# A change to a kernel

A Trainium2 kernel in raw Bass. Each change is traced through the code before it is run; then its result is given, and at the end why.

## The inputs

From the reference program:

~~~python
kernel_name = 'mk_decoder_postln_d2_seqx_r8_53abc7'
~~~

The reference program's inputs, by name, type and shape:

~~~text
x: float32 [32, 64, 256]
ctx_2048: float32 [32, 64, 256]
L0_attn_Wq: float32 [256, 256]
L0_attn_Wk: float32 [256, 256]
L0_attn_Wv: float32 [256, 256]
L0_attn_Wo: float32 [256, 256]
L0_attn_gamma: float32 [16]
L0_attn_beta: float32 [16]
L0_xattn_q_w: float32 [256, 256]
L0_xattn_q_b: float32 [256]
L0_xattn_k_w: float32 [256, 256]
L0_xattn_k_b: float32 [256]
L0_xattn_v_w: float32 [256, 256]
L0_xattn_v_b: float32 [256]
L0_xattn_k_img_w: float32 [256, 256]
L0_xattn_k_img_b: float32 [256]
L0_xattn_v_img_w: float32 [256, 256]
L0_xattn_v_img_b: float32 [256]
L0_xattn_o_w: float32 [256, 256]
L0_xattn_o_b: float32 [256]
L0_xattn_norm_q_w: float32 [256]
L0_xattn_norm_k_w: float32 [256]
L0_xattn_norm_k_img_w: float32 [256]
L0_ffn_Wg: float32 [16, 256]
L0_ffn_W1: float32 [16, 176, 256]
L0_ffn_W3: float32 [16, 176, 256]
L0_ffn_W2: float32 [16, 256, 176]
L0_ffn_Ws1: float32 [352, 256]
L0_ffn_Ws3: float32 [352, 256]
L0_ffn_Ws2: float32 [256, 352]
L1_attn_Wq: float32 [256, 256]
L1_attn_Wk: float32 [256, 64]
L1_attn_Wv: float32 [256, 64]
L1_attn_Wo: float32 [256, 256]
L1_xattn_Wq: float32 [256, 256]
L1_xattn_Wk: float32 [256, 256]
L1_xattn_Wv: float32 [256, 256]
L1_ffn_rw1: float32 [256, 128]
L1_ffn_rw2: float32 [128, 8]
L1_ffn_w1: float32 [8, 256, 1024]
L1_ffn_b1: float32 [8, 1024]
L1_ffn_w2: float32 [8, 1024, 256]
L1_ffn_b2: float32 [8, 256]
~~~

## The kernel

This version passes the check below. Parts that the changes do not touch are left out, as marked.

~~~python
import concourse.bass as bass
from concourse import mybir
from contextlib import ExitStack
import numpy as np
F32 = mybir.dt.float32
U32 = mybir.dt.uint32
ACT = mybir.ActivationFunctionType
ALU = mybir.AluOpType
AX = mybir.AxisListType.X
BATCH, SEQ, DIM = 32, 64, 256
TOKENS = BATCH * SEQ
P = 128
TILES = TOKENS // P
TG = 4
GROUPS = TILES // TG
GTOK = TG * P
KC = DIM // P
PER = P // SEQ
GSEQ = TG * PER
# ... lines 20 to 23 left out
H16, D16 = 16, 16
# ... lines 25 to 27 left out
class Event:
    def __init__(self, es, nc, name, per, primed=False, step=1, continues=None):
        self.per, self.step, self.primed = per, step, primed
        if continues is None:
            self.sem, self.base = es.enter_context(nc.semaphore(name)), 0
        else:
            assert not primed and not continues.primed and not continues.base
            self.sem, self.base = continues.sem, GROUPS * continues.per * continues.step
    def prime(self, engine):
        engine.sem_inc(self.sem, self.per * self.step)
    def at(self, g, k):
        return g * (self.per * self.step) + (k + 1 + (self.per if self.primed else 0)) * self.step + self.base
class Chain:
    def __init__(self, es, nc, name, per):
        self.sem, self.per, self.k = es.enter_context(nc.semaphore(name)), per, 0
# ... lines 43 to 48 left out
class Steps:
    def __init__(self, sem, k=0):
        self.sem, self.k = sem, k
    def __call__(self, engine, instruction):
        self.k += 1
        instruction.then_inc(self.sem, 1)
        engine.wait_ge(self.sem, self.k)
    def link(self, engine, _, instruction):
        self(engine, instruction)
class Ring:
    def __init__(self, banks, full, emptied, uses):
        self.banks, self.full, self.emptied, self.uses = banks, full, emptied, uses
        self.at = {name: i for i, (name, _) in enumerate(uses)}
        self.next = 0
        assert len(uses) % 2 == 0 and len(self.at) == len(uses) == full.per
    def bank(self, name):
        return self.banks[self.at[name] % 2]
    def rank(self, i):
        return sum(e == self.uses[i][1] for _, e in self.uses[:i])
    def before_fill(self, pe, g, name):
        i = self.at[name]
        assert i == self.next, (name, i, self.next)
        self.next += 1
        e = self.emptied[self.uses[i - 2][1]]
        if i >= 2:
            pe.wait_ge(e.sem, e.at(g, self.rank(i - 2)))
        else:
            pe.wait_ge(e.sem, e.at(g, self.rank(len(self.uses) + i - 2) - e.per))
    def begin(self, name):
        self.next = self.at[name] if name else 0
    def skip(self, engine, count, g, first, end):
# ... lines 80 to 85 stand in the diff
    def wait_filled_before(self, engine, g, name):
        engine.wait_ge(self.full.sem, self.full.at(g, self.at[name] - self.full.per))
    def wait_emptied_before(self, engine, g, name):
        i = self.at[name]
        e = self.emptied[self.uses[i][1]]
        engine.wait_ge(e.sem, e.at(g, self.rank(i) - e.per))
    def wait_full(self, engine, g, name):
        engine.wait_ge(self.full.sem, self.full.at(g, self.at[name]))
    def wait_emptied(self, engine, g, name):
        i = self.at[name]
        e = self.emptied[self.uses[i][1]]
        engine.wait_ge(e.sem, e.at(g, self.rank(i)))
def settle(engine, passed):
    engine.sem_inc(passed, 1)
def heads(ap, h):
    return ap.rearrange("p (h d) -> p h d", h=h)
# ... lines 102 to 104 left out
    last = max(lag for _, lag in stages)
# ... lines 106 to 111 left out
        self.fillers = {}
# ... lines 113 to 129 left out
    def names(self):
        out = []
        for s in range(TG + self.lag + 2):
            out += self.fillers.get(s, [])
            out += [(self.x + n, s - self.lag - k) for n, k in (("otr", 1), ("out", 2)) if 0 <= s - self.lag - k < TG]
        return out
def core_pe(nc, pe, g, c, ring, still, masked, S, OB, weights, turned, values, O, OT, ident, out_product,
            fill=None):
    hc = c.h // KC
    for step in range(TG + c.lag + 2):
# ... lines 140 to 188 left out
        if 0 <= step - c.lag - 1 < TG:
# ... lines 190 to 195 left out
            last.then_inc(ring.full.sem, 1)
        if 0 <= step - c.lag - 2 < TG:
# ... lines 198 to 200 left out
            out_product(ring.bank((c.x + "out", t)), t).then_inc(ring.full.sem, 1)
# ... lines 202 to 217 left out
def core_turned_output(nc, act, g, c, t, ring, OT):
# ... lines 219 to 227 left out
    nc.scalar.activation(dst, src, ACT.Copy).then_inc(ring.emptied["A"].sem, 1)
# ... lines 229 to 238 left out
def masks_dve(nc, g, dst, src, hm, c):
    for b in range(c.nb):
        mask_bank(nc, False, dst, src, hm, c, b, range(DVE_MASKS)).then_inc(c.masked.sem, 1)
def masks_act(nc, act, g, ring, last_turned, dst, src, hm, c):
    ring.wait_emptied(act, g, last_turned)
    for b in range(c.nb):
        mask_bank(nc, True, dst, src, hm, c, b, range(DVE_MASKS, 8)).then_inc(c.masked_act.sem, 1)
class Norm:
    def __init__(self, es, nc, fx, x, continues=None):
        self.fx = fx
# ... lines 249 to 259 left out
    def root(self, nc, pool, g, t, mv, rs, neghalf, chain, of=0):
# ... lines 261 to 268 left out
def softmax_scores(nc, dve, g, c, t, S, W, mx, chain, cneg):
    for b in range(2):
        u = 2 * t + b
        dve.wait_ge(c.s_full.sem, c.s_full.at(g, u))
        src, dst = heads(S[u % 4][:], 8), W[:, t % 2, 8 * b:8 * b + 8, :]
        top = mx[:, t, 8 * b:8 * b + 8]
        if cneg is not None:
            chain.link(dve, g, nc.vector.tensor_tensor(dst, src, cneg[:].unsqueeze(1).broadcast_to([P, 8, SEQ]),
                                                       ALU.add))
            src = dst
# ... lines 279 to 285 stand in the diff
                act.wait_ge(c.s_used.sem, c.s_used.at(g, 2 * step + b))
                part = W[:, step % 2, 8 * b:8 * b + 8, :]
                nc.scalar.activation(part, part, ACT.Exp, scale=scale).then_inc(c.p_ready.sem, 1)
        for name in c.fillers.get(step, []):
            empty(*name)
        if 0 <= step - 1 < TG:
            for b in range(2):
                u = 2 * (step - 1) + b
                act.wait_ge(c.pt_full.sem, c.pt_full.at(g, u))
                nc.scalar.activation(WT[:, (step - 1) % 2, 4 * b:4 * b + 4, :],
                                     S[u % 4][:].rearrange("p (j q) -> p j q", j=4),
# ... lines 297 to 302 stand in the diff
                         ACT.Copy).then_inc(ring.emptied["A"].sem, 1)
def turn(nc, pe, g, ring, name, sources, ident):
    for m, src in enumerate(sources):
        last = nc.tensor.transpose(ring.bank(name)[:, m * P:(m + 1) * P], src, ident[:])
    last.then_inc(ring.full.sem, 1)
# ... lines 308 to 310 left out
        last = nc.tensor.matmul(dst, stills[i], movings[i], start=i == 0, stop=i == n - 1)
# ... lines 312 to 314 left out
def layer0(nc, es, io, fx):
    PJ, SB, OB = fx.PJ, fx.SB, fx.OB
    la = Core(es, nc, "la_", H16, D16, True, True)
    xa = Core(es, nc, "xa_", H16, D16, False, True)
# ... lines 319 to 335 stand in the diff
    emptied = {k: ev("emptied" + k, sum(e == k for _, e in uses), True) for k in "AD"}
    ring = Ring(PJ, full, emptied, uses)
    fold = es.enter_context(nc.semaphore("l0_fold"))
    folded = es.enter_context(nc.semaphore("l0_folded"))
# ... lines 340 to 342 left out
    ld_x, ld_xt, ld_c = ev("ld_x", 1, step=16), ev("ld_xt", 1, step=16), ev("ld_c", 1, step=16)
    sq = ev("sq", TG)
    ss = ev("ss", 1)
    root = ev("root", 1)
    qn = ev("qn", TG)
    ssk, ssq = ev("ssk", TG), ev("ssq", TG)
# ... lines 349 to 352 left out
    fx.norms = (ln1, ln2)
    dve_chain = Chain(es, nc, "l0_dve_chain", 33)
    pool_chain = Chain(es, nc, "l0_pool_chain", 4 * TG)
    WLOADS, NLOADS = 4 * 16, 13 * 16
    with ExitStack() as mem:
        def sb(name, shape):
            return mem.enter_context(nc.sbuf_tensor("l0_" + name, shape, F32))
        wqk, wv = sb("wqk", [P, KC, 2 * DIM]), sb("wv", [P, KC, DIM])
        wo, wg = sb("wo", [P, KC, DIM]), sb("wg", [P, KC, E0])
        xwq, xwk, xwv, xwo = (sb("xw" + n, [P, KC, DIM]) for n in "qkvo")
        centre, gcentre = sb("centre", [P, P]), sb("gcentre", [P, P])
        gb, betab, cb = sb("gb", [P, 2]), sb("betab", [P, P]), sb("cb", [P, P])
        qb, kb, vb, ob = sb("qb", [P, DIM]), sb("kb", [P, DIM]), sb("vb", [P, P]), sb("ob", [P, DIM])
        nq, nk = sb("nq", [P, DIM]), sb("nk", [P, DIM])
        XIN, XTIN, CT = sb("XIN", [P, TG, DIM]), sb("XTIN", [P, KC, GTOK]), sb("CT", [P, KC, GTOK])
        X, XT = sb("X", [P, TG, DIM]), sb("XT", [P, KC, GTOK])
        QB, QN = sb("QB", [P, TG, 2 * DIM]), sb("QN", [P, TG, 2 * DIM])
        wnat = QN[:].rearrange("p (n m) o -> p n m o", n=2)[:, :, :, 0:DIM]
        QB2 = sb("QB2", [P, TG, 2 * DIM])
# ... lines 372 to 378 stand in the diff
        s1, s2 = sb("s1", [P, 2 * TG]), sb("s2", [P, 2 * TG])
        st, mv, rs = sb("st", [P, TG, 6]), sb("mv", [P, TG, 2]), sb("rs", [P, TG])
        den, mx = sb("den", [P, TG, H16]), sb("mx", [P, TG, H16])
# ... lines 382 to 388 left out
        with nc.Block() as block:
            @block.sync
            def _(sp):
# ... lines 392 to 400 left out
                def load(g, again):
                    if again:
                        ring.wait_filled_before(sp, g - 1, ("la_v", TG - 1))
                    sp.dma_start(XTIN[:], io["xT"][:, bass.ds(g * GTOK, GTOK)].rearrange(
                        "(m p) t -> p m t", p=P)).then_inc(ld_xt.sem, 16)
                    if again:
                        ring.wait_filled_before(sp, g, ("xa_v", TG - 1))
                    sp.dma_start(CT[:], io["cT"][:, bass.ds(g * GTOK, GTOK)].rearrange(
                        "(m p) t -> p m t", p=P)).then_inc(ld_c.sem, 16)
                    if again:
                        ring.wait_emptied_before(sp, g, ("la_out", TG - 1))
# ... lines 412 to 422 left out
            def _(pool):
                nc.gpsimd.memset(V[:], 0.0)
                nc.gpsimd.memset(V2[:], 0.0).then_inc(zeroed, 1)
                pool.wait_ge(zeroed, 1)
                for a in range(2):
                    half = slice(a * SEQ, (a + 1) * SEQ)
# ... lines 429 to 432 left out
                def roots(g, t, sums, src, dst, done, chain, at):
                    pool.wait_ge(sums.sem, sums.at(g, t))
                    settle(pool, fx.pool_passed)
                    chain.link(pool, at, nc.gpsimd.tensor_scalar(dst, src, 1.0 / DIM, EPS_RMS, ALU.mult, ALU.add))
                    nc.gpsimd.tensor_tensor(dst, dst, fx.neghalf[:, 0:1], ALU.pow).then_inc(done.sem, 1)
# ... lines 438 to 440 left out
                def group(g):
                    for t in range(TG):
                        ln1.root(nc, pool, g, t, mv, rs, fx.neghalf, pool_chain)
                    for t in range(TG):
                        roots(g, t, ssq, s1[:, TG + t:TG + t + 1], s2[:, TG + t:TG + t + 1], qr, pool_chain, g)
                    for t in range(TG):
                        ln2.root(nc, pool, g, t, mv, rs, fx.neghalf, pool_chain)
# ... lines 448 to 453 left out
                group(GROUPS - 1)
            @block.scalar
            def _(act):
# ... lines 457 to 485 stand in the diff
                                act.wait_ge(la.s_used.sem, la.s_used.at(g, step * la.nb + b))
                                part = W[:, step % 2, 8 * b:8 * b + 8, :]
                                nc.scalar.activation(part, part, ACT.Square, scale=0.25).then_inc(la.p_ready.sem, 1)
                        for name, t in la.fillers.get(step, []):
                            if name == "xa_trk":
                                turned(nc, act, g, ring, (name, t), QKT2[:, KC:2 * KC, t * P:(t + 1) * P], KC)
                        if 0 <= step - la.lag - 1 < TG:
                            core_turned_output(nc, act, g, la, step - la.lag - 1, ring, OT)
                    for n, t in xq_steps:
                        if n == "xa_xtr":
                            turned(nc, act, g, ring, (n, t), XT[:, :, t * P:(t + 1) * P], KC)
                        elif n == "xa_q":
                            ring.wait_emptied(act, g, (n, t))
                            nc.scalar.activation(SQ[:, t, 0:DIM], QB2[:, t, 0:DIM], ACT.Square,
                                                 accum_out=s1[:, TG + t:TG + t + 1]).then_inc(ssq.sem, 1)
# ... lines 501 to 507 stand in the diff
                            turned(nc, act, g, ring, (n, t), XT[:, :, t * P:(t + 1) * P], KC)
                    act.wait_ge(ln2.done.sem, ln2.done.at(g, TG - 1))
# ... lines 510 to 524 stand in the diff
            def _(dve):
                dve.wait_ge(fx.ready, fx.READY)
                dve.wait_ge(ld_w, WLOADS)
                nc.vector.tensor_scalar(gcentre[:], centre[:], gb[:, 0:1], None, ALU.mult)
                nc.vector.tensor_scalar(betab[:], fx.ones[:], gb[:, 1:2], None, ALU.mult).then_inc(folded, 1)
                dve.wait_ge(fold, 1)
                nc.vector.tensor_copy(cb[:], OB[0][:, 0:P])
                for n in range(2):
                    for m in range(KC):
                        last = nc.vector.tensor_copy(
                            wqk[:, m, n * DIM:(n + 1) * DIM], SB[2 * n + m][:, 0:DIM])
                last.then_inc(folded, 1)
# ... lines 537 to 566 stand in the diff
                                                ALU.add).then_inc(emptied["D"].sem, 1)
                        ring.wait_emptied(dve, g, (name, t))
# ... lines 569 to 576 stand in the diff
                                u = step * la.nb + b
                                dve.wait_ge(la.s_full.sem, la.s_full.at(g, u))
                                nc.vector.tensor_tensor(W[:, step % 2, 8 * b:8 * b + 8, :], heads(SB[u % 4][:], 8),
                                                        fx.cmask[:].unsqueeze(1).broadcast_to([P, 8, SEQ]),
                                                        ALU.mult).then_inc(la.s_used.sem, 1)
                        for name, t in la.fillers.get(step, []):
                            bank = ring.bank((name, t))
                            if name == "xa_v":
                                ring.wait_full(dve, g, (name, t))
                                for a in range(2):
                                    half = slice(a * SEQ, (a + 1) * SEQ)
# ... lines 588 to 591 left out
                                last.then_inc(emptied["D"].sem, 1)
# ... lines 593 to 608 left out
                    for n, t in xq_steps:
                        if n == "xa_q":
                            ring.wait_full(dve, g, (n, t))
                            nc.vector.tensor_tensor(QB2[:, t, 0:DIM], ring.bank((n, t))[:, 0:DIM], qb[:],
                                                    ALU.add).then_inc(emptied["D"].sem, 1)
                            if t == 0:
                                ring.wait_emptied(dve, g, ("xa_trk", TG - 1))
                            some_masks(KM, QKT2[:, KC:2 * KC], xa, t, range(DVE_MASKS), False)
                        elif n == "xa_trq":
                            dve.wait_ge(qr.sem, qr.at(g, t))
                            nc.vector.scalar_tensor_tensor(out=QB2[:, t, 0:DIM], in0=QB2[:, t, 0:DIM],
                                                           scalar=s2[:, TG + t:TG + t + 1], in1=nq[:],
                                                           op0=ALU.mult, op1=ALU.mult).then_inc(qn2.sem, 1)
# ... lines 622 to 627 stand in the diff
                            t = step - xa.lag - 2
# ... lines 629 to 651 stand in the diff
                pe.wait_ge(fx.ready, fx.READY)
                pe.wait_ge(ld_w, WLOADS)
                pe.wait_ge(folded, 1)
                nc.tensor.matmul(OB[0][:, 0:P], betab[:], centre[:], start=True, stop=True)
# ... lines 656 to 661 left out
                last.then_inc(fold, 1)
                pe.wait_ge(folded, 2)
                pe.wait_ge(ld_n, NLOADS)
                def project(g, name, t, x, w):
# ... lines 666 to 686 stand in the diff
                            pe.wait_ge(kn2.sem, kn2.at(g, t))
                            return turn(nc, pe, g, ring, (name, t),
                                        [QB2[:, t, DIM + m * P:DIM + (m + 1) * P] for m in range(KC)], fx.ident)
                        bank = ring.bank((name, t))
                        for s in range(PER):
                            tok = slice(t * P + s * SEQ, t * P + (s + 1) * SEQ)
                            for a in range(2):
                                last = product(nc, bank[a * SEQ:(a + 1) * SEQ, s * P:(s + 1) * P],
                                               [CT[:, m, tok] for m in range(KC)],
                                               [xwv[:, m, a * P:(a + 1) * P] for m in range(KC)])
                        last.then_inc(full.sem, 1)
                    def out_la(bank, t):
                        return product(nc, bank[:, 0:DIM], chunks(OT, t), [wo[:, m, :] for m in range(KC)])
                    core_pe(nc, pe, g, la, ring, QKT[:, KC:2 * KC], QM, SB, OB, W, None, V, O, OT, fx.ident, out_la,
                            context)
                    for n, t in xq_steps:
                        if n == "xa_q":
                            ring.before_fill(pe, g, (n, t))
                            ring.wait_emptied(pe, g, ("xa_xtr", t))
                            dst = ring.bank((n, t))[:, 0:DIM]
                            product(nc, dst, chunks(XT, t), [xwq[:, m, :] for m in range(KC)]).then_inc(full.sem, 1)
                        else:
                            ring.before_fill(pe, g, (n, t))
                            if n == "xa_xtr":
                                pe.wait_ge(ln1.done.sem, ln1.done.at(g, t))
                                src = X
                            else:
                                pe.wait_ge(qn2.sem, qn2.at(g, t))
# ... lines 715 to 723 stand in the diff
                        if n == "r_xtr":
                            pe.wait_ge(ln2.done.sem, ln2.done.at(g, t))
                            turn(nc, pe, g, ring, (n, t), [X[:, t, m * P:(m + 1) * P] for m in range(KC)], fx.ident)
                        else:
# ... lines 728 to 744 stand in the diff
    def __init__(self, es, nc, mem, kept, x, e, k, groups, slot_tiles, first_tile,
                 row_shift):
        self.e, self.k, self.groups, self.slot_tiles, self.first_tile = e, k, groups, slot_tiles, first_tile
        self.row_shift = row_shift
        sb = lambda n, shape, dt=F32: mem.enter_context(nc.sbuf_tensor(x + n, shape, dt))
# ... lines 750 to 767 left out
        sem = lambda n: es.enter_context(nc.semaphore(x + n))
# ... lines 769 to 771 left out
        self.steps = Steps(sem("steps"))
# ... lines 773 to 869 left out
def tile_pipeline(engine, step, n, split=0, at_split=None):
# ... lines 871 to 882 left out
def moe0(nc, es, io, fx):
# ... lines 884 to 886 left out
    with ExitStack() as mem:
        def sb(name, shape, dt=F32):
            return mem.enter_context(nc.sbuf_tensor("m0_" + name, shape, dt))
        def sem(name):
            return es.enter_context(nc.semaphore("m0_" + name))
# ... lines 892 to 908 left out
        with nc.Block() as block:
            @block.sync
            def _(sp):
# ... lines 912 to 938 left out
            def _(pool):
# ... lines 940 to 948 left out
            def _(act):
                r.on_act(nc, act)
                def rows(j, b):
                    act.wait_ge(t_full, j + 5)
                    nc.scalar.activation(XGT[:, b % 2, :], BT[b % 2][:, 0:KC * P], ACT.Copy).then_inc(t_used, 1)
# ... lines 954 to 975 left out
            def _(dve):
# ... lines 977 to 994 left out
            def _(pe):
# ... lines 996 to 1043 left out
def layer1(nc, es, io, fx):
    PJ, SB, OB = fx.PJ, fx.SB, fx.OB
# ... lines 1046 to 1048 left out
    xq_steps = staggered(("xb_xtr", 0), ("xb_q", 1))
    engine_of = {"xb_out": "D", "sa_out": "D", "r1_logit": "D"}
    sa.fillers = {i: [(n, t), (n, t + 1)] for i, (n, t) in enumerate((n, t) for n in ("xb_k", "xb_v") for t in (0, 2))}
# ... lines 1052 to 1056 left out
    uses = [(n, engine_of.get(n[0], "A")) for n in names]
    def ev(name, per, primed=False, step=1):
        return Event(es, nc, "l1_" + name, per, primed, step)
    full = ev("full", len(uses), True)
    emptied = {k: ev("emptied" + k, sum(e == k for _, e in uses), True) for k in "AD"}
    ring = Ring(PJ, full, emptied, uses)
    zeroed = es.enter_context(nc.semaphore("l1_zeroed"))
    ld_n = es.enter_context(nc.semaphore("l1_ld_n"))
    ld_c = ev("ld_c", 1, step=16)
# ... lines 1066 to 1070 left out
    kn, qn = ev("kn", TG), ev("qn", TG)
    kept_x = ev("kept_x", 1, True, 16)
    ln0, (ln1, ln2) = Norm(es, nc, fx, "l1n0_"), (Norm(es, nc, fx, None, n) for n in fx.norms)
    dve_chain = Chain(es, nc, "l1_dve_chain", 6 + 3 * TG + 2 + 2 * 2 * TG + 2 * TG - 1)
# ... lines 1075 to 1077 left out
    with ExitStack() as mem:
        def sb(name, shape, dt=F32):
            return mem.enter_context(nc.sbuf_tensor("l1_" + name, shape, dt))
        wq, wk, wv, wo = sb("wq", [P, KC, DIM]), sb("wk", [P, KC, DIM]), sb("wv", [P, KC, SEQ]), sb("wo", [P, KC, DIM])
        xwq, xwkv = sb("xwq", [P, KC, DIM]), sb("xwkv", [P, KC, 2 * DIM])
        rw1, rw2 = sb("rw1", [P, KC, P]), sb("rw2", [P, E1])
        XIN, SH, GA = sb("XIN", [P, TG, DIM]), sb("SH", [P, SHARED, TG, DIM]), sb("GA", [P, TG, TOP0, DIM])
        slots, weight = sb("slots", [P, TG, TOP0], U32), sb("weight", [P, TG, TOP0])
        CT, X, XT = sb("CT", [P, KC, GTOK]), sb("X", [P, TG, DIM]), sb("XT", [P, KC, GTOK])
        QKT, KN, QN = sb("QKT", [P, 2 * KC, GTOK]), sb("KN", [P, TG, DIM]), sb("QN", [P, TG, DIM])
        KT, QT = sb("KT", [P, KC, GTOK]), sb("QT", [P, KC, GTOK])
        SQK = QN
        QM = sb("QM", [P, KC, GSEQ, 16, SEQ])
        KM = QM[:].rearrange("p m s h q -> p (m s h q)")[:, 0:KC * GSEQ * 8 * SEQ].rearrange(
            "p (m s h q) -> p m s h q", m=KC, s=GSEQ, h=8)
        W, WT = sb("W", [P, 2, H32, SEQ]), sb("WT", [P, 2, H16 // 2, P])
        VS, VX = sb("VS", [P, TG, PER, 8, 2 * 17]), sb("VX", [P, TG, H32, 2 * 9])
        O, OT, HR = sb("O", [P, 2, DIM]), sb("OT", [P, KC, GTOK]), sb("HR", [P, GTOK])
        SS, R = sb("SS", [P, 2, TG, H32]), sb("R", [P, 2, TG, H32])
# ... lines 1097 to 1100 left out
        SQ = WT[:].rearrange("p a j q -> p (a j q)")[:, 0:TG * DIM].rearrange("p (t o) -> p t o", t=TG)
        WS = W[:, :, 0:H16, :]
        with nc.Block() as block:
            @block.sync
            def _(sp):
# ... lines 1106 to 1118 left out
            def _(pool):
# ... lines 1120 to 1122 left out
                for a in range(2):
                    half = slice(a * SEQ, (a + 1) * SEQ)
# ... lines 1125 to 1159 left out
            def _(act):
# ... lines 1161 to 1163 left out
                with act.Fori(0, GROUPS) as g:
# ... lines 1165 to 1168 left out
                        nc.scalar.activation(squares[:, t, :], src, ACT.Square).then_inc(emptied["A"].sem, 1)
                    def empty(name, t):
# ... lines 1171 to 1173 left out
                        for s in range(PER):
                            half = slice(s * SEQ, (s + 1) * SEQ)
                            last = nc.scalar.activation(VX[half, t, :, s * 9:s * 9 + 8],
                                                        heads(ring.bank((name, t))[half, 0:DIM], H32), ACT.Copy)
                        last.then_inc(emptied["A"].sem, 1)
# ... lines 1179 to 1184 left out
                                                 ACT.Copy).then_inc(emptied["A"].sem, 1)
                    masks_act(nc, act, g, ring, ("sa_k", KC - 1), KM, QKT[:, KC:2 * KC], fx.hm16, sa)
                    for t in range(TG):
                        name = ("sa_v", t)
                        ring.wait_full(act, g, name)
                        for a in range(2):
                            half = slice(a * SEQ, (a + 1) * SEQ)
# ... lines 1192 to 1195 left out
                        last.then_inc(emptied["A"].sem, 1)
# ... lines 1197 to 1203 left out
                    nc.scalar.activation(R[:], SS[:], ACT.Sqrt, bias=fx.epsrms[:, 0:1],
                                         scale=1.0 / D32).then_inc(root.sem, 1)
# ... lines 1206 to 1255 left out
                        nc.vector.tensor_tensor(x, y, x, ALU.add).then_inc(emptied["D"].sem, 1)
# ... lines 1257 to 1304 left out
                                            1.0, None, ALU.mult).then_inc(emptied["D"].sem, 1)
# ... lines 1306 to 1375 left out
def moe1(nc, es, io, fx):
# ... lines 1377 to 1379 left out
    with ExitStack() as kept:
        def keep(name, shape):
            return kept.enter_context(nc.sbuf_tensor("m1_" + name, shape, F32))
        def sem(name):
            return es.enter_context(nc.semaphore("m1_" + name))
        AC, ZB = keep("AC", [P, TILES, E2]), keep("ZB", [P, DIM])
        z_done = sem("z_done")
        with ExitStack() as mem:
            def sb(name, shape):
                return mem.enter_context(nc.sbuf_tensor("m1_" + name, shape, F32))
# ... lines 1390 to 1587 left out
        PAIRS, AHEAD = TILES // 2, 4
# ... lines 1589 to 1597 left out
        with ExitStack() as mem:
            def sb(name, shape):
                return mem.enter_context(nc.sbuf_tensor("fin_" + name, shape, F32))
            X, GA = sb("X", [P, TILES, DIM]), sb("GA", [P, TILES, TOP1, DIM])
# ... lines 1602 to 1679 left out
def decoder(nc, io, stages=3):
    es = ExitStack()
    with es:
        fx = Fixed()
        def sb(name, shape):
            return es.enter_context(nc.sbuf_tensor(name, shape, F32))
        banks = [es.enter_context(nc.psum_tensor(f"bank{i}", [P, 512], F32)) for i in range(8)]
        fx.PJ, fx.SB, fx.OB = banks[0:2], banks[2:6], banks[6:8]
        fx.ident, fx.ones = sb("ident", [P, P]), sb("ones", [P, P])
        fx.cmask = sb("cmask", [P, SEQ])
        fx.cneg = sb("cneg", [P, SEQ])
        fx.hm16 = sb("hm16", [P, 8])
        fx.hm8 = sb("hm8", [P, 16])
        fx.neghalf, fx.epsln, fx.epsrms = sb("neghalf", [P, 1]), sb("epsln", [P, 1]), sb("epsrms", [P, 1])
        fx.NS0 = -(-((TOKENS * TOP0 + E0 * (P - 1)) // P) // 4) * 4
        fx.NS1 = -(-((TOKENS * TOP1 + E1 * (P - 1)) // P) // 4) * 4
        rows = SHARED * TOKENS + fx.NS0 * P
        fx.xs, fx.ys = (nc.dram_tensor(n, (rows, DIM), F32).ap() for n in ("xs", "ys"))
        fx.xs1, fx.ys1 = (nc.dram_tensor(n, (rows, DIM), F32).ap() for n, rows in
                          (("xs1", TOKENS + fx.NS1 * P), ("ys1", fx.NS1 * P)))
        fx.tri = sb("tri", [P, NGRP, NGRP])
        fx.last_first = sb("last_first", [P, E0])
        fx.before = sb("before", [P, P])
        fx.thresholds = sb("thresholds", [P, TILES])
        fx.tile_row = sb("tile_row", [P, fx.NS0])
        fx.zeros = sb("zeros", [P, DIM])
        fx.slots_zeroed = es.enter_context(nc.semaphore("slots_zeroed"))
        fx.slots_zeroed1 = es.enter_context(nc.semaphore("slots_zeroed1"))
        fx.LG, fx.LG1 = sb("LG", [P, TILES, E0]), sb("LG1", [P, TILES, E1])
        (fx.pos0, fx.wt0), (fx.pos1, fx.wt1) = (
            (es.enter_context(nc.sbuf_tensor(n + "pos", [P, TILES, k], U32)), sb(n + "wt", [P, TILES, k]))
            for n, k in (("r0_", TOP0), ("r1_", TOP1)))
        fx.ready = es.enter_context(nc.semaphore("constants"))
        fx.READY = 15 * 16
        fx.dve_passed, fx.pool_passed = (es.enter_context(nc.semaphore(n)) for n in ("dve_passed", "pool_passed"))
# ... lines 1715 to 1779 left out
    both = [np.concatenate([a["L0_ffn_" + n], a["L0_ffn_" + m].reshape(SHARED, I0, DIM)]) for n, m in
            (("W1", "Ws1"), ("W3", "Ws3"))]
# ... lines 1782 to 1805 left out
~~~

## The check

Each version is built for the chip and then run in the instruction-level simulator with its race detector on. The run must end, and the outputs must be finite and agree with the reference within bounds. A version can fail by a data race, a semaphore race, a deadlock, NaN or inf, wrong values, a read of memory that it has not written, or a refusal by the build. The simulator fills memory that was never written with NaN and refuses most reads of bytes that still belong to an earlier tile.

## Change 1, to the kernel above

~~~diff
--- before.py
+++ after.py
@@ -80,6 +80,8 @@
         a, b = self.at[first] if first else 0, self.at[end] if end else len(self.uses)
         before, n = (sum(count is self.full or self.emptied[e] is count for _, e in part)
                      for part in (self.uses[:a], self.uses[a:b]))
+        if n == 0:
+            return
         if a:
             engine.wait_ge(count.sem, count.at(g, before - 1))
         engine.sem_inc(count.sem, n)
@@ -279,7 +281,7 @@
         chain.link(dve, g, nc.vector.tensor_reduce(top, src, AX, ALU.max))
         nc.vector.tensor_tensor(dst, src, top.unsqueeze(2).broadcast_to([P, 8, SEQ]),
                                 ALU.subtract).then_inc(c.s_used.sem, 1)
-def softmax_act(nc, act, g, c, ring, S, W, WT, OT, scale, empty=None):
+def softmax_act(nc, act, g, c, ring, S, W, WT, OT, scale, empty=None, each=None):
     for step in range(TG + c.lag + 1):
         if step < TG:
             for b in range(2):
@@ -297,6 +299,8 @@
                                      ACT.Copy).then_inc(c.pt_used.sem, 1)
         if 0 <= step - c.lag - 1 < TG:
             core_turned_output(nc, act, g, c, step - c.lag - 1, ring, OT)
+        if each is not None:
+            each(step)
 def turned(nc, act, g, ring, name, dst, n):
     ring.wait_full(act, g, name)
     nc.scalar.activation(dst, ring.bank(name)[:, 0:n * P].rearrange("p (m q) -> p m q", m=n),
@@ -319,17 +323,15 @@
     xq_steps = staggered(("xa_xtr", 0), ("xa_q", 1), ("xa_trq", 3))
     fx.linear_core, fx.softmax_core = la, xa
     rt_steps = staggered(("r_xtr", 0), ("r_logit", 1))
-    eng = {"xa_xtr": "A", "xa_q": "D", "xa_trq": "A", "r_xtr": "A", "r_logit": "D"}
     la.values_ahead = 1
     la.fillers = {step: [(n, t), (n, t + 1)] for step, n, t in (
         (0, "xa_v", 0), (1, "xa_v", 2), (2, "xa_trk", 0), (3, "xa_trk", 2))}
-    uses = [(("la_tr", t), "A") for t in range(TG)]
-    core_eng = {"xa_k": "D", "xa_v": "D", "xa_trk": "A", "la_otr": "A", "la_out": "D", "xa_otr": "A", "xa_out": "D"}
-    uses += [(n, core_eng[n[0]]) for n in la.names()] + [((n, t), eng[n]) for n, t in xq_steps]
-    uses += [(n, core_eng[n[0]]) for n in xa.names()]
-    ahead = [((n, t), e) for n, e in (("la_qk", "D"), ("la_v", "A"), ("xa_k", "D")) for t in range(TG)]
-    uses += ahead + [((n, t), eng[n]) for n, t in rt_steps]
-    ahead = [n for n, _ in ahead]
+    order = [(n, t) for n in ("la_qk", "la_v", "xa_k") for t in range(TG)]
+    xa.fillers = {0: order[0:2], 1: order[2:4], 2: order[4:8], 3: order[8:12]}
+    AHEAD, AFTER, TURN, ROUTER = order[0], ("xa_otr", 0), ("la_tr", 0), ("r_xtr", 0)
+    names = la.names() + xq_steps + xa.names() + [("la_tr", t) for t in range(TG)] + rt_steps
+    by_dve = ("la_qk", "xa_k", "xa_v", "la_out", "xa_q", "xa_out", "r_logit")
+    uses = [(n, "D" if n[0] in by_dve else "A") for n in names]
     def ev(name, per, primed=False, step=1):
         return Event(es, nc, "l0_" + name, per, primed, step)
     full = ev("full", len(uses), True)
@@ -372,7 +374,7 @@
         QKT, QKT2 = sb("QKT", [P, 2 * KC, GTOK]), sb("QKT2", [P, 2 * KC, GTOK])
         QM, KM = sb("QM", [P, KC, GSEQ, 8, SEQ]), sb("KM", [P, KC, GSEQ, 8, SEQ])
         W, WT = sb("W", [P, 2, H16, SEQ]), sb("WT", [P, 2, H16 // 2, P])
-        SQ = WT[:].rearrange("p a j q -> p (a j q)").rearrange("p (t o) -> p t o", t=TG)
+        SQ = sb("SQ", [P, TG, 2 * DIM])
         V, V2 = sb("V", [P, TG, H16, 2 * 17]), sb("V2", [P, TG, PER, 8, 2 * 17])
         O, OT = sb("O", [P, 2, DIM]), sb("OT", [P, KC, GTOK])
         SS, RS = sb("SS", [P, TG, 32]), sb("RS", [P, TG, 32])
@@ -457,29 +459,31 @@
                 kept_x.prime(act)
                 act.wait_ge(fx.ready, fx.READY)
                 act.wait_ge(zeroed, 2)
-                def inputs(g):
-                    for t in range(TG):
-                        ring.wait_emptied(act, g - 1, ("la_qk", t))
+                def inputs(g, name, t):
+                    if name == "la_qk":
+                        ring.wait_emptied(act, g - 1, (name, t))
                         nc.scalar.activation(SQ[:, t, :], QB[:, t, :], ACT.Square).then_inc(sq.sem, 1)
-                    for t in range(TG):
-                        name = ("la_v", t)
-                        ring.wait_full(act, g - 1, name)
+                    elif name == "la_v":
+                        ring.wait_full(act, g - 1, (name, t))
                         for s in range(PER):
                             half = slice(s * SEQ, (s + 1) * SEQ)
                             last = nc.scalar.activation(V[half, t, :, s * 17:s * 17 + 16],
-                                                        heads(ring.bank(name)[half, 0:DIM], H16), ACT.Copy)
+                                                        heads(ring.bank((name, t))[half, 0:DIM], H16), ACT.Copy)
                         last.then_inc(emptied["A"].sem, 1)
-                    act.wait_ge(ss.sem, ss.at(g, 0))
+                    else:
+                        if t == 0:
+                            act.wait_ge(ss.sem, ss.at(g, 0))
+                        ring.wait_emptied(act, g - 1, (name, t))
+                        nc.scalar.activation(SQ[:, t, 0:DIM], QB2[:, t, DIM:2 * DIM], ACT.Square,
+                                             accum_out=s1[:, t:t + 1]).then_inc(ssk.sem, 1)
+                def roots(g):
                     nc.scalar.activation(RS[:], SS[:], ACT.Sqrt, bias=fx.epsln[:, 0:1],
                                          scale=1.0 / D16).then_inc(root.sem, 1)
-                    for t in range(TG):
-                        ring.wait_emptied(act, g - 1, ("xa_k", t))
-                        nc.scalar.activation(SQ[:, t, 0:DIM], QB2[:, t, DIM:2 * DIM], ACT.Square,
-                                             accum_out=s1[:, t:t + 1]).then_inc(ssk.sem, 1)
-                def group(g):
-                    for t in range(TG):
-                        turned(nc, act, g, ring, ("la_tr", t), QKT[:, :, t * P:(t + 1) * P], 2 * KC)
-                    masks_act(nc, act, g, ring, ("la_tr", TG - 1), QM, QKT, fx.hm16, la)
+                def turned_inputs(g):
+                    for t in range(TG):
+                        turned(nc, act, g - 1, ring, ("la_tr", t), QKT[:, :, t * P:(t + 1) * P], 2 * KC)
+                    masks_act(nc, act, g - 1, ring, ("la_tr", TG - 1), QM, QKT, fx.hm16, la)
+                def group(g, more):
                     for step in range(TG + la.lag + 2):
                         if step < TG:
                             for b in range(la.nb):
@@ -501,7 +505,17 @@
                             some_masks(KM, QKT2[:, KC:2 * KC], xa, t, range(DVE_MASKS, 8), True)
                         else:
                             turned(nc, act, g, ring, (n, t), QKT2[:, 0:KC, t * P:(t + 1) * P], KC)
-                    softmax_act(nc, act, g, xa, ring, SB, W, WT, OT, 0.25)
+                    def ahead(name, t):
+                        if more:
+                            inputs(g + 1, name, t)
+                        elif (name, t) == AHEAD:
+                            ring.skip(act, emptied["A"], g, AHEAD, AFTER)
+                    softmax_act(nc, act, g, xa, ring, SB, W, WT, OT, 0.25, ahead,
+                                lambda step: roots(g + 1) if more and step == TG else None)
+                    if more:
+                        turned_inputs(g + 1)
+                    else:
+                        ring.skip(act, emptied["A"], g, TURN, ROUTER)
                 def router(g):
                     for n, t in rt_steps:
                         if n == "r_xtr":
@@ -510,15 +524,17 @@
                     for n in range(SHARED):
                         act.dma_start(fx.xs[bass.ds(g * GTOK + n * TOKENS, GTOK), :].rearrange(
                             "(t p) d -> p t d", p=P), X[:]).then_inc(kept_x.sem, 16)
-                ring.skip(act, emptied["A"], -1, None, ahead[0])
-                inputs(0)
-                ring.skip(act, emptied["A"], -1, ("r_xtr", 0), None)
+                ring.skip(act, emptied["A"], -1, None, AHEAD)
+                for name in order:
+                    inputs(0, *name)
+                roots(0)
+                ring.skip(act, emptied["A"], -1, AFTER, TURN)
+                turned_inputs(0)
+                ring.skip(act, emptied["A"], -1, ROUTER, None)
                 with act.Fori(0, GROUPS - 1) as g:
-                    group(g)
-                    inputs(g + 1)
+                    group(g, True)
                     router(g)
-                group(GROUPS - 1)
-                ring.skip(act, emptied["A"], GROUPS - 1, ahead[0], ("r_xtr", 0))
+                group(GROUPS - 1, False)
                 router(GROUPS - 1)
                 act.wait_ge(kept_x.sem, 16 * SHARED * (GROUPS + 1))
             @block.vector
@@ -537,30 +553,34 @@
                 dve.wait_ge(folded, 2)
                 dve.wait_ge(ld_n, NLOADS)
                 dve.wait_ge(zeroed, 2)
-                def inputs(g, chain, at):
-                    for t in range(TG):
-                        name = ("la_qk", t)
-                        ring.wait_full(dve, g - 1, name)
+                def inputs(g, name, t):
+                    bank = ring.bank((name, t))
+                    if name == "la_qk":
+                        ring.wait_full(dve, g - 1, (name, t))
                         nc.vector.tensor_tensor(QB[:, t, :].rearrange("p (n o) -> p n o", o=P),
-                                                ring.bank(name)[:].rearrange("p (n o) -> p n o", o=P),
+                                                bank[:].rearrange("p (n o) -> p n o", o=P),
                                                 cb[:].unsqueeze(1).broadcast_to([P, 4, P]),
                                                 ALU.add).then_inc(emptied["D"].sem, 1)
-                    for t in range(TG):
-                        dve.wait_ge(sq.sem, sq.at(g, t))
-                        last = nc.vector.tensor_reduce(SS[:, t, :], heads(SQ[:, t, :], 32), AX, ALU.add)
-                    last.then_inc(ss.sem, 1)
-                    for t in range(TG):
-                        name = ("xa_k", t)
-                        ring.wait_full(dve, g - 1, name)
-                        nc.vector.tensor_tensor(QB2[:, t, DIM:2 * DIM], ring.bank(name)[:, 0:DIM], kb[:],
+                    elif name == "xa_k":
+                        if t == 0:
+                            for u in range(TG):
+                                dve.wait_ge(sq.sem, sq.at(g, u))
+                                last = nc.vector.tensor_reduce(SS[:, u, :], heads(SQ[:, u, :], 32), AX, ALU.add)
+                            last.then_inc(ss.sem, 1)
+                        ring.wait_full(dve, g - 1, (name, t))
+                        nc.vector.tensor_tensor(QB2[:, t, DIM:2 * DIM], bank[:, 0:DIM], kb[:],
                                                 ALU.add).then_inc(emptied["D"].sem, 1)
+                def normalise(g, chain, at):
                     dve.wait_ge(root.sem, root.at(g, 0))
                     chain.link(dve, at, nc.vector.reciprocal(RS[:], RS[:]))
                     for t in range(TG):
                         nc.vector.tensor_tensor(heads(QN[:, t, :], 32), heads(QB[:, t, :], 32),
                                                 RS[:, t, :].unsqueeze(2).broadcast_to([P, 32, 16]),
                                                 ALU.mult).then_inc(qn.sem, 1)
-                def group(g):
+                def mask_inputs(g):
+                    ring.wait_emptied(dve, g - 1, ("la_tr", TG - 1))
+                    masks_dve(nc, g, QM, QKT, fx.hm16, la)
+                def group(g, more):
                     def residual(name, t, old, norm):
                         ring.wait_full(dve, g, (name, t))
                         nc.vector.tensor_tensor(X[:, t, :], ring.bank((name, t))[:, 0:DIM], old,
@@ -569,8 +589,6 @@
                         if norm is ln2:
                             dve_chain.link(dve, g, nc.vector.tensor_tensor(X[:, t, :], X[:, t, :], ob[:], ALU.add))
                         norm.moments(nc, dve, g, t, X[:, t, :], st, mv, dve_chain)
-                    ring.wait_emptied(dve, g, ("la_tr", TG - 1))
-                    masks_dve(nc, g, QM, QKT, fx.hm16, la)
                     for step in range(TG + la.lag + 3):
                         if step < TG:
                             for b in range(la.nb):
@@ -622,6 +640,11 @@
                     for step in range(TG + xa.lag + 3):
                         if step < TG:
                             softmax_scores(nc, dve, g, xa, step, SB, W, mx, dve_chain, None)
+                        for name, t in xa.fillers.get(step, []):
+                            if more:
+                                inputs(g + 1, name, t)
+                            elif (name, t) == AHEAD:
+                                ring.skip(dve, emptied["D"], g, AHEAD, AFTER)
                         if 0 <= step - xa.lag < TG:
                             core_outputs(nc, dve, g, xa, step - xa.lag, OB, O, den, dve_chain, None)
                         if 0 <= step - xa.lag - 2 < TG:
@@ -629,23 +652,29 @@
                             residual("xa_out", t, X[:, t, :], ln2)
                         if 0 <= step - xa.lag - 3 < TG:
                             ln2.apply(nc, dve, g, step - xa.lag - 3, X[:, step - xa.lag - 3, :], mv, rs)
+                        if more and step == TG + 1:
+                            normalise(g + 1, dve_chain, g)
+                    if more:
+                        mask_inputs(g + 1)
                 def router(g):
                     for t in range(TG):
                         name = ("r_logit", t)
                         ring.wait_full(dve, g, name)
                         nc.vector.tensor_scalar(fx.LG[:, bass.ds(g * TG + t, 1), :], ring.bank(name)[:, 0:E0].unsqueeze(1),
                                                 1.0, None, ALU.mult).then_inc(emptied["D"].sem, 1)
-                ring.skip(dve, emptied["D"], -1, None, ahead[0])
-                inputs(0, Steps(folded, 2), 0)
-                ring.skip(dve, emptied["D"], -1, ("r_xtr", 0), None)
+                ring.skip(dve, emptied["D"], -1, None, AHEAD)
+                for name in order:
+                    inputs(0, *name)
+                normalise(0, Steps(folded, 2), 0)
+                ring.skip(dve, emptied["D"], -1, AFTER, TURN)
+                mask_inputs(0)
+                ring.skip(dve, emptied["D"], -1, ROUTER, None)
                 with dve.Fori(0, GROUPS - 1) as g:
-                    group(g)
-                    inputs(g + 1, dve_chain, g)
+                    group(g, True)
                     router(g)
                 dve_chain.close()
                 dve_chain.k = 0
-                group(GROUPS - 1)
-                ring.skip(dve, emptied["D"], GROUPS - 1, ahead[0], ("r_xtr", 0))
+                group(GROUPS - 1, False)
                 router(GROUPS - 1)
             @block.tensor
             def _(pe):
@@ -666,21 +695,21 @@
                     ring.before_fill(pe, g, (name, t))
                     dst = ring.bank((name, t))[:, 0:w.shape[2]]
                     product(nc, dst, chunks(x, t), [w[:, m, :] for m in range(KC)]).then_inc(full.sem, 1)
-                def inputs(g):
-                    pe.wait_ge(ld_xt.sem, ld_xt.at(g, 0))
-                    for t in range(TG):
-                        project(g - 1, "la_qk", t, XTIN, wqk)
-                    for t in range(TG):
-                        project(g - 1, "la_v", t, XTIN, wv)
-                    pe.wait_ge(ld_c.sem, ld_c.at(g, 0))
-                    for t in range(TG):
-                        project(g - 1, "xa_k", t, CT, xwk)
-                def group(g):
+                def inputs(g, name, t):
+                    if (name, t) == ("la_qk", 0):
+                        pe.wait_ge(ld_xt.sem, ld_xt.at(g, 0))
+                    if (name, t) == ("xa_k", 0):
+                        pe.wait_ge(ld_c.sem, ld_c.at(g, 0))
+                    x, w = {"la_qk": (XTIN, wqk), "la_v": (XTIN, wv), "xa_k": (CT, xwk)}[name]
+                    project(g - 1, name, t, x, w)
+                def turn_inputs(g):
+                    for t in range(TG):
+                        ring.before_fill(pe, g - 1, ("la_tr", t))
+                        pe.wait_ge(qn.sem, qn.at(g, t))
+                        turn(nc, pe, g - 1, ring, ("la_tr", t), [QN[:, t, i * P:(i + 1) * P] for i in range(4)],
+                             fx.ident)
+                def group(g, more):
                     ring.begin(None)
-                    for t in range(TG):
-                        ring.before_fill(pe, g, ("la_tr", t))
-                        pe.wait_ge(qn.sem, qn.at(g, t))
-                        turn(nc, pe, g, ring, ("la_tr", t), [QN[:, t, i * P:(i + 1) * P] for i in range(4)], fx.ident)
                     def context(name, t):
                         ring.before_fill(pe, g, (name, t))
                         if name == "xa_trk":
@@ -715,9 +744,21 @@
                                 src = QB2
                             turn(nc, pe, g, ring, (n, t), [src[:, t, m * P:(m + 1) * P] for m in range(KC)], fx.ident)
                     ring.wait_emptied(pe, g, ("xa_trq", TG - 1))
+                    def ahead(name, t):
+                        if more:
+                            inputs(g + 1, name, t)
+                        elif (name, t) == AHEAD:
+                            ring.skip(pe, full, g, AHEAD, AFTER)
+                            ring.begin(AFTER)
                     def out_xa(bank, t):
                         return product(nc, bank[:, 0:DIM], chunks(OT, t), [xwo[:, m, :] for m in range(KC)])
-                    core_pe(nc, pe, g, xa, ring, QKT2[:, 0:KC], KM, SB, OB, W, WT, V2, O, OT, fx.ident, out_xa)
+                    core_pe(nc, pe, g, xa, ring, QKT2[:, 0:KC], KM, SB, OB, W, WT, V2, O, OT, fx.ident, out_xa,
+                            ahead)
+                    if more:
+                        turn_inputs(g + 1)
+                    else:
+                        ring.skip(pe, full, g, TURN, ROUTER)
+                        ring.begin(ROUTER)
                 def router(g):
                     for n, t in rt_steps:
                         ring.before_fill(pe, g, (n, t))
@@ -728,17 +769,18 @@
                             ring.wait_emptied(pe, g, ("r_xtr", t))
                             product(nc, ring.bank((n, t))[:, 0:E0], chunks(XT, t),
                                     [wg[:, m, :] for m in range(KC)]).then_inc(full.sem, 1)
-                ring.skip(pe, full, -1, None, ahead[0])
-                ring.begin(ahead[0])
-                inputs(0)
-                ring.skip(pe, full, -1, ("r_xtr", 0), None)
+                ring.skip(pe, full, -1, None, AHEAD)
+                ring.begin(AHEAD)
+                for name in order:
+                    inputs(0, *name)
+                ring.skip(pe, full, -1, AFTER, TURN)
+                ring.begin(TURN)
+                turn_inputs(0)
+                ring.skip(pe, full, -1, ROUTER, None)
                 with pe.Fori(0, GROUPS - 1) as g:
-                    group(g)
-                    inputs(g + 1)
+                    group(g, True)
                     router(g)
-                group(GROUPS - 1)
-                ring.skip(pe, full, GROUPS - 1, ahead[0], ("r_xtr", 0))
-                ring.begin(("r_xtr", 0))
+                group(GROUPS - 1, False)
                 router(GROUPS - 1)
 I32 = mybir.dt.int32
 class Route:
~~~

### Trace

1. Hunks in order.
 - `Ring.skip`: early return when `n == 0`.
 - `softmax_act`: new `each(step)` callback.
 - layer0 `uses`: la_qk, la_v and xa_k become `xa.fillers` at steps 0 to 3. la_tr moves from the front of the ring to just before `rt_steps`.
 - `SQ`: its own tensor instead of a view of WT.
 - ACT: `inputs` per name, `roots`, `turned_inputs`, `ahead`, new skips.
 - DVE: `inputs`, `normalise`, `mask_inputs`, skips at AHEAD.
 - PE: `inputs` per name, `turn_inputs`, skips AHEAD..AFTER and TURN..ROUTER.

2. Does the `n == 0` return drop a needed increment? The printed calls cover non-empty ranges for their counts: TURN..ROUTER is skipped only for "A" (4 la_tr) and for full, and AFTER..TURN holds 4 xa_out for "D". It is inert.

3. Are AHEAD..AFTER exactly the 12 `order` names? `names()` puts fillers of step s before otr/out of step s, and xa_otr 0 falls at s = lag + 1. Fillers end at 3, so lag >= 2 is needed. xa's lag is in left-out lines. The softmax path copies WT for step - 1, so products at step - 2 fit lag 2, and the 12 are then contiguous. Nothing printed contradicts it.

4. SQ space: TG * 2 * DIM * 4 = 8192 bytes. The listed l0 tensors come to about 196 KiB with SQ, and the printed fixed tensors add a few KiB. Lines 382 to 388 and some constants are left out, so the total cannot be formed. The Trainium skill page on SBUF gives about 208 KiB usable, and nothing printed exceeds it.

5. SQ, SS and RS hazards. ACT squares write SQ at fillers 0 and 1. DVE at xa_k 0 waits `sq.at(g, u)` for all u, reduces, then increments ss. ACT waits ss before it overwrites SQ with the xa_k squares. `roots(g + 1)` at step TG runs on ACT after that same ss wait, and DVE issued that reduction after the previous `normalise` read RS. `normalise` waits root. Closed.

6. QB and QB2. DVE rewrites QB after its own earlier sq waits, so ACT's reads are over. QB2's k half was last read by PE for xa_trk, and DVE waited `("xa_trk", TG - 1)` emptied during the xa_q steps. V is written by ACT after la_v is full, which PE issues behind all of la's products. Closed.

7. Loads. XTIN for g waits for la_v of the earlier inputs, and CT for xa_v of group g - 1. Both occur before xa of group g - 1, where they are consumed. No cycle appears.

8. Counts with three groups in the loop (GROUPS = 4). In the prologue PE skips 0..AHEAD, does 12 fills, skips AFTER..TURN, does 4 la_tr fills, and skips ROUTER..end: one full period. A and D follow the same order. `dve_chain` gets the same link count per loop trip, with reciprocal moved within it. Counts agree.

9. Deadlock at step 3 of xa? PE fills xa_k 0 to 3. DVE empties them after its scores, with sq complete from ACT steps 0 and 1; ACT then squares. PE's xa_otr 0 waits for xa_k 2 emptied. Everything progresses.

10. Last group, first skip. `ring.skip(pe, full, g, AHEAD, AFTER)` removes 12 real uses. xa_otr 0 then waits on the skipped xa_k 2, released by DVE at step 0. Is the actual earlier occupant protected? Those banks were last used in the xq steps, and PE waits `("xa_trq", TG - 1)` emptied beforehand. Closed.

11. Last group, second skip: does r_xtr 0 find its bank free? The ring tail is: s = lag+4: otr 3, out 2; s = lag+5: out 3; then la_tr 0 to 3, then r_xtr 0. With out 2 at index i, out 3 is i+1, la_tr is i+2..i+5, and r_xtr 0 is i+6. Parity puts r_xtr 0 in the bank of xa_out 2.

12. Waits in front of r_xtr 0 on PE:
 - `ring.skip(pe, full, g, TURN, ROUTER)` waits only for full through out 3, which is PE's own filling.
 - `before_fill` takes `self.uses[i - 2]` = la_tr 2, an "A" use. Its increment comes from `ring.skip(act, emptied["A"], g, TURN, ROUTER)`. ACT waits there only for its own otr 3. No line there waits for DVE to have emptied xa_out.
 - `pe.wait_ge(ln2.done.sem, ln2.done.at(g, 0))`.

13. Does ln2.done for t = 0 imply that out 2 is read? DVE runs `residual("xa_out", t, ...)` at step lag+2+t and `ln2.apply` for t at lag+3+t. With lag 2, step 5 does residual(1) then apply(0); step 6 does residual(2) then apply(1). So apply(0) precedes the read of xa_out 2. out 2's own fill waits for out 1 emptied, and out 3's fill waits for otr 3 (index minus 2), an ACT use. None forces residual(2).

14. Was this closed in the old order? There r_xtr 0 followed xa_k, so i - 2 was xa_k 2, a "D" use, skipped by DVE only after `group(GROUPS - 1)` had finished every residual. That ordering went with la_tr moving next to the router. In loop trips the real la_tr 0 waits for out 2 emptied, so only the last group is exposed.

15. Timing: out 3 needs only OT from ACT, while DVE is slowed by each tile's moments chain and Pool's root. As soon as apply(0) signals, PE may transpose X tile 0 into the bank that DVE's residual(2) is about to read. The second r_xtr similarly meets out 3's bank, with only la_tr 3 and ln2.done(1) before it. The Trainium skill's PSUM page says that a TensorE write and a VectorE read of one bank and quadrant at once collide, and the hardware does not arbitrate.

16. Weighing: the loop trips and counts look sound. The last group's router fill into xa_out's bank has no ordering edge to DVE's read, and a race detector would see that on any schedule. Overwritten xa_out values could follow, but the unordered access comes first. The forecast is a data race in PSUM.

Verdict before the run: it fails with a data race (chance of passing: 7 in 100).

### Result

The version failed with a data race.

~~~text
PsumBankConflict: PSUM bank conflict (core 0): PE WRITE(bank0) and the earlier DVE READ(bank0) both use PSUM bank 0, partitions 0-31, and nothing orders them: the earlier instruction is DVE instruction #557 and engine PE is only synchronized with DVE instructions through #556.
Prior Instruction I-1596 : DVE TensorTensor wait:S[l0_full]>=287 out=[dt.float32@l0_X_set+512:[[1024, 128], [1, 256]]] in=[dt.float32@bank0_set:[[512, 128], [1, 256]], dt.float32@l0_X_set+512:[[1024, 128], [1, 256]]] op=AluOpType.add  update:S[l0_emptiedD]++1
Current Instruction I-2801 :  PE Matmult wait:S[l0n2_done]>=13 out=[dt.float32@bank0_set:[[512, 128], [1, 128]]] in=[dt.float32@ident_set:[[128, 128], [1, 128]], dt.float32@l0_X_set:[[1024, 128], [1, 128]]] start_tensor_calc=True stop_tensor_calc=True is_transpose=True tile_size=(128, 128) tile_position=(0, 0) 
~~~

## Trying a fix

Steps 11 to 13 found it: `l0_full>=287` is index 46, `xa_out` 2 of the last group, read at `X` offset 512. `l0n2_done>=13` is `r_xtr` 0, same bank0. Repair: one PE wait for DVE's `xa_out` 3 read covers both banks.

~~~diff
--- before.py
+++ after.py
@@ -758,4 +758,5 @@
                         turn_inputs(g + 1)
                     else:
+                        ring.wait_emptied(pe, g, ("xa_out", TG - 1))
                         ring.skip(pe, full, g, TURN, ROUTER)
                         ring.begin(ROUTER)
~~~

With 28 D uses a period and rank 23, the wait asks for 136, reached only when DVE has read `xa_out` 3, hence `xa_out` 2 too. PE has issued every product DVE needs by then, so no cycle appears, and no count changes. Loop trips and prologue already have real or ordered releases. Left-out Pool and load lines could hide a second fault in the last router or later, but the run had reached the last group. Chance of passing: 88 in 100.

The patched version passed the check.

The run confirms that the added PE wait closes the reported conflict and that no second fault hid behind it in the simulator; the patched version was not run on a chip. It is a cure. It orders `r_xtr` 0, which needs only `xa_out` 2 read, behind `xa_out` 3 too, giving up that overlap in the last group alone. One wait per tile before the first two router fills would keep it; that form was not run.

## Why change 1 failed

Rule, from the code and the message: a skipped use's increment shows that an older real occupant of its bank was read only if it is ordered after that read. ACT made this one without waiting for DVE's read. The old order had the "D" use xa_k 2 there, skipped by DVE only after `group(GROUPS - 1)`. A chip would be exposed too: simultaneous access is an unarbitrated collision, and an early PE write would replace the data (not run).

The trace in hindsight. Steps 11 to 13 decided it and hold; step 14 found the lost protection.

Step 3 rested on xa's left-out lag. The build settles it, because the prologue's twelve `order` fills passed the `before_fill` assertion that each is the next index, while 287 would be the same for a smaller lag. Step 15's "The second r_xtr" rests on the left-out `staggered`; whatever use is index 53, it shares xa_out 3's bank, and the added wait covers that read too. Step 4's full space total rested on left-out lines; the patched version's build and pass settle that doubt, as they do the counts and SQ hazards of steps 5 and 8, in the simulator only.

To carry over. When ring uses are reordered and some are skipped in the last trip, take the first real fill of each bank after each skip, find the last real occupant of that bank, and check that a wait covers that occupant's reader. A skip's increment covers it only if the engine that makes it has waited for that read, or made that read itself and then put a wait or an explicit drain before the increment, as `skip` does here by waiting on its own count before its `sem_inc`.
